# A change to a kernel

A Trainium2 kernel in Tile. Each change is traced through the code before it is run; then its result is given, and at the end why.

## The inputs

From the reference program:

~~~python
kernel_name = 'mk_seq_postln_d1_jaxref_r8_41ce86'
_drawn_inputs = setup_inputs
def setup_inputs(seed: int=0):
    np.random.seed(seed)
    _w = jnp.asarray
    def _L0_attn_setup():
        import jax, jax.numpy as jnp
        import numpy as np
        HEADS = 16
        DIM_HEAD = 64
        B, T, C = (4, 256, 128)
        def apply_rope(x):
            d = x.shape[-1]
            seq_len = x.shape[1]
            inv_freq = 1.0 / 10000.0 ** (jnp.arange(0, d, 2, dtype=jnp.float32) / d)
            pos = jnp.arange(seq_len, dtype=jnp.float32)
            ang = pos[:, None] * inv_freq[None, :]
            sin = jnp.sin(ang)[None]
            cos = jnp.cos(ang)[None]
            x1, x2 = (x[..., 0::2], x[..., 1::2])
            rot = jnp.stack([x1 * cos - x2 * sin, x1 * sin + x2 * cos], axis=-1)
            return rot.reshape(x.shape)
        key = jax.random.key(seed)
        ks = jax.random.split(key, 6)
        inner = HEADS * DIM_HEAD
        w = 0.02
        return {'x': jax.random.normal(ks[0], (B, T, C), dtype=jnp.float32), 'Wq': jax.random.normal(ks[1], (C, inner), dtype=jnp.float32) * w, 'Wk': jax.random.normal(ks[2], (C, inner), dtype=jnp.float32) * w, 'Wv': jax.random.normal(ks[3], (C, inner), dtype=jnp.float32) * w, 'Wo': jax.random.normal(ks[4], (inner, C), dtype=jnp.float32) * w, 'bo': jnp.zeros((C,), dtype=jnp.float32)}
    _L0_attn_in = _L0_attn_setup()
    def _L0_ffn_setup():
        import jax, jax.numpy as jnp
        import numpy as np
        B, S, H, E, K, I = (4, 256, 128, 8, 2, 512)
        GATE_EPS = 1e-06
        LN_EPS = 1e-05
        key = jax.random.key(seed)
        k0, k1, k2, k3 = jax.random.split(key, 4)
        x = jax.random.normal(k0, (B, S, H), jnp.float32)
        gate_w = jax.random.normal(k1, (E, H), jnp.float32) * np.float32(np.sqrt(2.0 / (H + E)))
        expert_bias = jnp.zeros((E,), jnp.float32)
        w_up = jax.random.normal(k2, (E, I, H), jnp.float32) * np.float32(np.sqrt(2.0 / (H + I)))
        w_down = jax.random.normal(k3, (E, H, I), jnp.float32) * np.float32(np.sqrt(2.0 / (H + I)))
        return {'x': x, 'gate_w': gate_w, 'expert_bias': expert_bias, 'w_up': w_up, 'w_down': w_down}
    _L0_ffn_in = _L0_ffn_setup()
    _d = {'L0_attn_x': _L0_attn_in['x'], 'L0_attn_Wq': _L0_attn_in['Wq'], 'L0_attn_Wk': _L0_attn_in['Wk'], 'L0_attn_Wv': _L0_attn_in['Wv'], 'L0_attn_Wo': _L0_attn_in['Wo'], 'L0_attn_bo': _L0_attn_in['bo'], 'L0_ffn_gate_w': _L0_ffn_in['gate_w'], 'L0_ffn_expert_bias': _L0_ffn_in['expert_bias'], 'L0_ffn_w_up': _L0_ffn_in['w_up'], 'L0_ffn_w_down': _L0_ffn_in['w_down']}
    _x0 = _d['L0_attn_x']
    _d['L0_attn_x'] = jax.random.normal(jax.random.fold_in(jax.random.key(seed), 1), (8, 512, 128), dtype=_x0.dtype)
    del _x0
    return _d
def setup_inputs(seed=0):
    import zlib
    import numpy as np
    out = dict(_drawn_inputs(seed))
    spreads = {'L0_attn_bo': (0.0, 0.1), 'L0_ffn_expert_bias': (0.0, 0.1)}
    factors = {'L0_attn_Wq': 8.0, 'L0_attn_Wk': 8.0}
    for name, (base, spread) in spreads.items():
        noise = np.random.default_rng([zlib.crc32(name.encode()), seed]).standard_normal(out[name].shape)
        drawn = base * np.exp(spread * noise) if base else spread * noise
        out[name] = jnp.asarray(drawn.astype(out[name].dtype))
    for name, factor in factors.items():
        out[name] = (out[name] * factor).astype(out[name].dtype)
    return out
~~~

## The kernel

This version passes the check below. Parts that the changes do not touch are left out, as marked.

~~~python
from contextlib import ExitStack
import numpy as np
import concourse.bass as bass
import concourse.tile as tile
from concourse import mybir
from concourse._compat import with_exitstack
from concourse.bass import IndirectOffsetOnAxis
from concourse.masks import make_identity
F32 = mybir.dt.float32
F16 = mybir.dt.float16
BF16 = mybir.dt.bfloat16
I32 = mybir.dt.int32
U32 = mybir.dt.uint32
AF = mybir.ActivationFunctionType
ALU = mybir.AluOpType
AX = mybir.AxisListType
P = 128
B, T, C = 8, 512, 128
NT = T // P
HEADS, HD = 16, 64
INNER = HEADS * HD
NPAIR = HEADS // 2
E, I, K = 8, 512, 2
NI = I // P
TOK = B * T
SX = 16.0
SW = 1024.0
SQ = 8.0
SO = 64.0
MS = 16.0
# ... lines 31 to 38 stand in the diff
    shape = list(ap.shape)
    shape.insert(axis, n)
    return ap.unsqueeze(axis).to_broadcast(shape)
@with_exitstack
def moe_transformer_kernel(ctx: ExitStack, tc: tile.TileContext, x, xT, wq, wk, wv, wo, bo, gwT, ebias, wuT, wdT, ropec, ropes, out, dbg=None):
    nc = tc.nc
    PS = bass.MemoryType.PSUM
    cpool = ctx.enter_context(tc.tile_pool(name="cpool", bufs=1))
    dpool = ctx.enter_context(tc.tile_pool(name="dpool", bufs=1, space=bass.MemoryType.DRAM))
    ident = cpool.tile([P, P], F32, tag="ident", name="ident")
    make_identity(nc, ident)
    cosT = cpool.tile([P, T], F32, tag="cosT", name="cosT")
    sinT = cpool.tile([P, T], F32, tag="sinT", name="sinT")
    nc.sync.dma_start(cosT, ropec)
    nc.sync.dma_start(sinT, ropes)
    cmask = cpool.tile([P, T], F32, tag="cmask", name="cmask")
    nc.gpsimd.memset(cmask, 0.0)
    nc.gpsimd.affine_select(
        cmask[:, T - P :], cmask[:, T - P :], pattern=[[-1, P]], compare_op=ALU.is_ge, fill=-1.0e30, base=0, channel_multiplier=1
    )
    triu = cpool.tile([P, P], BF16, tag="triu", name="triu")
    nc.gpsimd.memset(triu, 1.0)
    nc.gpsimd.affine_select(triu, triu, pattern=[[1, P]], compare_op=ALU.is_gt, fill=0.0, base=0, channel_multiplier=-1)
    ones16 = cpool.tile([P, P], BF16, tag="ones16", name="ones16")
    nc.gpsimd.memset(ones16, 1.0)
    iota8 = cpool.tile([P, E], F32, tag="iota8", name="iota8")
    nc.gpsimd.iota(iota8, pattern=[[1, E]], base=0, channel_multiplier=0, allow_small_or_imprecise_dtypes=True)
    toki = cpool.tile([P, B * NT], F32, tag="toki", name="toki")
    nc.gpsimd.iota(toki, pattern=[[P * K, B * NT]], base=0, channel_multiplier=K, allow_small_or_imprecise_dtypes=True)
    gw = cpool.tile([P, E], F32, tag="gw", name="gw")
    nc.sync.dma_start(gw, gwT)
    eb_b = cpool.tile([P, E], F32, tag="eb_b", name="eb_b")
    nc.sync.dma_start(eb_b, ebias.unsqueeze(0).to_broadcast([P, E]))
    wts = cpool.tile([P, B * NT, K], F32, tag="wts", name="wts")
    base = cpool.tile([P, E], F32, tag="base", name="base")
    nc.vector.memset(base, 0.0)
    Dbuf = dpool.tile([E * CAP, DW], F16, tag="Dbuf", name="Dbuf")
    Zbuf = dpool.tile([TOK * K + NTILE * P, C], F32, tag="Zbuf", name="Zbuf")
    W16 = dpool.tile([E, P, 4 * I], F16, tag="W16", name="W16")
    fill = cpool.tile([P, DW], F16, tag="fill", name="fill")
    nc.vector.memset(fill, 0.0)
    for e in range(E):
        nc.scalar.dma_start(Dbuf[e * CAP : e * CAP + P, :], fill)
    ident16 = cpool.tile([P, P], F16, tag="ident16", name="ident16")
    nc.vector.tensor_copy(ident16, ident)
    identb = cpool.tile([P, P], F16, tag="identb", name="identb")
    nc.vector.tensor_scalar_mul(identb, ident, BIG)
    dmask = cpool.tile([P, P], F16, tag="dmask", name="dmask")
    nc.gpsimd.memset(dmask, 0.0)
    nc.gpsimd.affine_select(dmask, dmask, pattern=[[1, P]], compare_op=ALU.is_ge, fill=-60000.0, base=0, channel_multiplier=-1)
    mhalf = cpool.tile([P, 4 * NT], F32, tag="mhalf", name="mhalf")
    nc.gpsimd.memset(mhalf, -0.5)
    X1 = dpool.tile([TOK, C], F32, tag="X1", name="X1")
    bo_b = cpool.tile([P, C], F32, tag="bo_b", name="bo_b")
    nc.sync.dma_start(bo_b, bo.unsqueeze(0).to_broadcast([P, C]))
    wqkv_h = cpool.tile([P, 3, INNER], F16, tag="wqkv_h", name="wqkv_h")
    wqkv_l = cpool.tile([P, 3, INNER], F16, tag="wqkv_l", name="wqkv_l")
    wo_h = cpool.tile([P, NPAIR, C], F16, tag="wo_h", name="wo_h")
    wo_l = cpool.tile([P, NPAIR, C], F16, tag="wo_l", name="wo_l")
    attn = ctx.enter_context(ExitStack())
    stage = attn.enter_context(tc.tile_pool(name="stage", bufs=2))
    p2 = attn.enter_context(tc.tile_pool(name="p2", bufs=2))
    psp = attn.enter_context(tc.tile_pool(name="psp", bufs=2, space=PS))
    def split(dst_h, dst_l, src, scale):
        nc.scalar.activation(dst_h, src, AF.Copy, scale=scale)
        nc.vector.scalar_tensor_tensor(dst_l, src, scale, dst_h, ALU.mult, ALU.subtract)
    for i, w in enumerate((wq, wk, wv)):
        for hf in range(2):
            cs = slice(hf * T, hf * T + T)
            st = stage.tile([P, T], F32, tag="st", name="st")
            nc.sync.dma_start(st, w[:, cs])
            split(wqkv_h[:, i, cs], wqkv_l[:, i, cs], st, SW)
    for hf in range(2):
# ... lines 112 to 128 stand in the diff
        st = stage.tile([P, T], F32, tag="st", name="st")
        nc.sync.dma_start(st, xT[:, b * T : b * T + T])
# ... lines 131 to 272 stand in the diff
        for t in range(NT):
            nc.vector.bn_stats(st6[:, t], src[:, t])
            nc.vector.bn_aggr(mv[:, t], st6[:, t])
        rs = p2.tile([P, NT], F32, tag="rs" + tag, name="rs")
        ve = p2.tile([P, NT], F32, tag="ve" + tag, name="ve")
        nt = p2.tile([P, NT], F32, tag="nt" + tag, name="nt")
        nc.vector.tensor_scalar_add(ve, mv[:, :, 1], 1e-5)
        nc.gpsimd.tensor_tensor(rs, ve, mhalf[:, 0:NT], ALU.pow)
        nc.vector.tensor_tensor(nt, rs, rs, ALU.mult)
        nc.vector.scalar_tensor_tensor(nt, nt, -0.5, ve, ALU.mult, ALU.mult)
# ... lines 283 to 306 stand in the diff
        nc.sync.dma_start(st[:, 1], wdT[:, e].rearrange("p b c -> p (b c)"))
# ... lines 308 to 313 stand in the diff
        nc.vector.tensor_scalar_mul(D[:, :, 0:C], xb, SX)
        nc.vector.scalar_tensor_tensor(D[:, :, C : 2 * C], xb, SX, D[:, :, 0:C], ALU.mult, ALU.subtract)
        pt = psp.tile([P, NT, P], F32, tag="proj", name="pt")
        for t in range(NT):
# ... lines 318 to 328 stand in the diff
            nc.vector.max(m8[:, t], L[:, t])
            nc.vector.max_index(i8[:, t], m8[:, t], L[:, t])
# ... lines 331 to 336 stand in the diff
        nc.vector.tensor_tensor(den, ex[:, :, 0], ex[:, :, 1], ALU.add)
        nc.vector.scalar_tensor_tensor(den, z, 1e-6, den, ALU.mult, ALU.add)
        nc.vector.reciprocal(den, den)
        nc.vector.tensor_tensor(wts[:, b * NT : b * NT + NT], ex[:, :, 0:K], bc(den, 2, K), ALU.mult)
        ef = p2.tile([P, NT, K], F32, tag="ef", name="ef")
        nc.vector.tensor_copy(ef, i8[:, :, 0:K])
# ... lines 343 to 352 stand in the diff
                nc.tensor.matmul(pk[:, t], ones16, Cc[:, t2], start=(t2 == 0), stop=(t == NT and t2 == NT - 1))
            if t < NT:
                nc.tensor.matmul(pk[:, t], triu, Cc[:, t], start=(t == 0), stop=True)
        rk = p2.tile([P, NT, E], F32, tag="rk", name="rk")
        nc.vector.tensor_tensor(rk, pk[:, 0:NT], bc(base, 1, NT), ALU.add)
        nc.vector.scalar_tensor_tensor(rk, bc(iota8, 1, NT), float(CAP), rk, ALU.mult, ALU.add)
        nc.vector.tensor_tensor(base, pk[:, NT], base, ALU.add)
        nc.vector.tensor_tensor(O, O, bc(rk, 2, K), ALU.mult)
        sl = p2.tile([P, NT, K], F32, tag="sl", name="sl")
        nc.vector.tensor_reduce(sl, O, AX.X, ALU.add)
        si = p2.tile([P, NT, K], I32, tag="si", name="si")
        nc.vector.tensor_copy(si, sl)
        for t in range(NT):
            for k in range(K):
                nc.gpsimd.indirect_dma_start(
# ... lines 368 to 390 stand in the diff
    mps = ctx.enter_context(tc.tile_pool(name="mps", bufs=2, space=PS))
    def tt(name, shape=(NTILE,), dt=F32):
        return tpool.tile([P, *shape], dt, tag=name, name=name)
    V = nc.vector
    i128 = tt("i128", (32 * (CAP // 4096) or CAP // P,))
    NB_ = CAP // P
    nc.gpsimd.iota(i128, pattern=[[P, NB_]], base=0, channel_multiplier=0, allow_small_or_imprecise_dtypes=True)
    jt, pj, dum = tt("jt"), tt("pj"), tt("dum")
    nc.gpsimd.iota(jt, pattern=[[1, NTILE]], base=0, channel_multiplier=0, allow_small_or_imprecise_dtypes=True)
    nc.gpsimd.iota(pj, pattern=[[0, NTILE]], base=0, channel_multiplier=1, allow_small_or_imprecise_dtypes=True)
    nc.gpsimd.iota(dum, pattern=[[P, NTILE]], base=TOK * K, channel_multiplier=1, allow_small_or_imprecise_dtypes=True)
    big = tt("big", (E, NB_))
    V.tensor_tensor(big, bc(base, 2, NB_), bc(i128, 1, E), ALU.is_gt)
    tl, ci, ce = tt("tl", (E,)), tt("ci", (E,)), tt("ce", (E,))
    V.tensor_reduce(tl, big, AX.X, ALU.add)
    V.tensor_copy(ci[:, 0:1], tl[:, 0:1])
    for e in range(1, E):
        V.tensor_tensor(ci[:, e : e + 1], ci[:, e - 1 : e], tl[:, e : e + 1], ALU.add)
    V.tensor_tensor(ce, ci, tl, ALU.subtract)
    lastt = tt("lastt", (1,))
    V.tensor_scalar_add(lastt, ci[:, E - 1 : E], -1.0)
    jj, over = tt("jj"), tt("over")
    V.tensor_scalar(jj, jt, lastt, None, ALU.min)
    V.tensor_scalar(over, jt, lastt, 1.0e6, ALU.is_gt, ALU.mult)
    G = tt("G", (NTILE, E))
    ex_, nj, cj = tt("ex_"), tt("nj"), tt("cj")
    V.tensor_tensor(G, bc(jj, 2, E), bc(ci, 1, NTILE), ALU.is_ge)
    V.tensor_reduce(ex_, G, AX.X, ALU.add)
    V.tensor_tensor(G, bc(ex_, 2, E), bc(iota8, 1, NTILE), ALU.is_equal)
    G2 = tt("G2", (NTILE, E))
    V.tensor_tensor(G2, G, bc(base, 1, NTILE), ALU.mult)
    V.tensor_reduce(nj, G2, AX.X, ALU.add)
    V.tensor_tensor(G2, G, bc(ce, 1, NTILE), ALU.mult)
    V.tensor_reduce(cj, G2, AX.X, ALU.add)
    thr, s0, r, val = tt("thr"), tt("s0"), tt("r"), tt("val")
    V.tensor_tensor(thr, jj, cj, ALU.subtract)
    V.tensor_scalar_mul(thr, thr, float(P))
    V.tensor_scalar_add(s0, nj, -float(P))
    V.tensor_tensor(s0, s0, thr, ALU.min)
    V.tensor_scalar_max(s0, s0, 0.0)
    V.tensor_tensor(r, s0, pj, ALU.add)
    V.tensor_tensor(thr, thr, over, ALU.add)
    V.tensor_tensor(thr, r, thr, ALU.is_ge)
    V.tensor_tensor(val, r, nj, ALU.is_lt)
    V.tensor_tensor(val, val, thr, ALU.mult)
    V.scalar_tensor_tensor(s0, ex_, float(CAP), s0, ALU.mult, ALU.add)
    ti = tt("ti", (NTILE, 2), I32)
    V.tensor_copy(ti[:, :, 0], s0)
    V.tensor_copy(ti[:, :, 1], ex_)
    SP = [mybir.EngineType.SP]
    why = "the table is built in range on the chip"
    for j in range(NTILE):
        row = nc.values_load(ti[0:1, j, 0:1], engines=SP, min_val=0, max_val=E * CAP - P, skip_runtime_bounds_check_because=why)
        ei = nc.values_load(ti[0:1, j, 1:2], engines=SP, min_val=0, max_val=E - 1, skip_runtime_bounds_check_because=why)
        Dt = mpool.tile([P, DW], F16, tag="Dt", name=f"Dt{j}")
        nc.sync.dma_start(Dt, Dbuf[bass.ds(row, P), :])
        w = mpool.tile([P, 2, 2, I], F16, tag="w", name=f"w{j}")
        nc.sync.dma_start(w.rearrange("p a b c -> p (a b c)"), W16[bass.ds(ei, 1)].rearrange("e p c -> p (e c)"))
        meta = Dt[:, 2 * C :].bitcast(F32)
        ia = mpool.tile([P, 1], F32, tag="ia", name="ia")
        ii = mpool.tile([P, 1], I32, tag="ii", name="ii")
        V.scalar_tensor_tensor(ia, meta[:, 1:2], ex_[:, j : j + 1], meta[:, 0:1], ALU.not_equal, ALU.add)
        V.scalar_tensor_tensor(ia, ia, dum[:, j : j + 1], val[:, j : j + 1], ALU.subtract, ALU.mult)
        V.tensor_tensor(ii, ia, dum[:, j : j + 1], ALU.add)
        pt = mps.tile([P, 2, P], F16, tag="pt", name="pt")
        for i in range(2):
            nc.tensor.transpose(pt[:, i], Dt[:, i * C : i * C + C], ident16)
        xt = mpool.tile([P, 2, P], F16, tag="xt", name="xt")
        V.tensor_copy(xt, pt)
        ph = mps.tile([P, NI, P], F32, tag="ph", name="ph")
        for ib in range(NI):
            bs = slice(ib * P, ib * P + P)
            nc.tensor.matmul(ph[:, ib], w[:, 0, 0, bs], xt[:, 0], start=True, stop=False)
            nc.tensor.matmul(ph[:, ib], w[:, 0, 0, bs], xt[:, 1], start=False, stop=False)
            nc.tensor.matmul(ph[:, ib], w[:, 0, 1, bs], xt[:, 0], start=False, stop=True)
        h = mpool.tile([P, NI, P], F32, tag="h", name="h")
        nc.scalar.activation(h, ph, AF.Gelu, scale=1.0 / (SX * SW))
        hh = mpool.tile([P, NI, P], F16, tag="hh", name="hh")
        hl = mpool.tile([P, NI, P], F16, tag="hl", name="hl")
        V.tensor_scalar_mul(hh, h, SH)
        V.scalar_tensor_tensor(hl, h, SH, hh, ALU.mult, ALU.subtract)
        py = mps.tile([P, C], F32, tag="py", name="py")
        for ib in range(NI):
            bs = slice(ib * P, ib * P + P)
            nc.tensor.matmul(py, hh[:, ib], w[:, 1, 0, bs], start=(ib == 0), stop=False)
            nc.tensor.matmul(py, hl[:, ib], w[:, 1, 0, bs], start=False, stop=False)
            nc.tensor.matmul(py, hh[:, ib], w[:, 1, 1, bs], start=False, stop=(ib == NI - 1))
        y = mpool.tile([P, C], F32, tag="y", name="y")
        nc.scalar.activation(y, py, AF.Copy, scale=1.0 / (SH * SW))
# ... lines 480 to 482 left out
    for b in range(B):
        z = mpool.tile([P, NT, K, C], F32, tag="zz", name=f"zz{b}")
        nc.sync.dma_start(z, Zbuf[b * T * K : (b + 1) * T * K, :].rearrange("(t p k) c -> p t k c", p=P, k=K))
        xb = mpool.tile([P, NT, C], F32, tag="xb", name=f"xb{b}")
        nc.sync.dma_start(xb, X1[b * T : b * T + T, :].rearrange("(t p) c -> p t c", p=P))
        m = mpool.tile([P, NT, C], F32, tag="m", name="m")
        f = mpool.tile([P, NT, C], F32, tag="f", name="f")
        for t in range(NT):
            g = b * NT + t
            V.tensor_scalar(m[:, t], z[:, t, 0], wts[:, g, 0:1], None, ALU.mult)
            V.scalar_tensor_tensor(m[:, t], z[:, t, 1], wts[:, g, 1:2], m[:, t], ALU.mult, ALU.add)
        layer_norm(f, m, "b", mpool)
        V.scalar_tensor_tensor(m, xb, 2.0, f, ALU.mult, ALU.add)
        layer_norm(f, m, "c", mpool)
        nc.sync.dma_start(out[b].rearrange("(t p) c -> p t c", p=P), f)
def rope_tables():
    inv = (1.0 / np.float32(10000.0) ** (np.arange(0, HD, 2, dtype=np.float32) / np.float32(HD))).astype(np.float32)
    ang = (np.arange(T, dtype=np.float32)[:, None] * inv[None, :]).astype(np.float32)
    s = np.float32(SQ / (SX * SW))
# ... lines 502 to 507 left out
_OUTS = [((B, T, C), 'float32')]
def layout(inputs):
# ... lines 510 to 512 left out
    return {
        'x': x,
        'xT': x.reshape(TOK, C).T,
# ... lines 516 to 522 left out
        'wuT': a['L0_ffn_w_up'].transpose(2, 0, 1).reshape(C, E * I),
        'wdT': a['L0_ffn_w_down'].transpose(0, 2, 1).reshape(E, NI, P, C).transpose(2, 0, 1, 3),
# ... lines 525 to 527 left out
def kernel(**inputs):
    import concourse.bacc as _bacc
    import concourse.tile as _tile
    from concourse import mybir as _mybir
    from concourse.bass_utils import run_bass_kernel_spmd as _run
    nc = _bacc.Bacc("TRN2", target_bir_lowering=False, num_devices=1)
    arrays, args = {}, []
    for name, a in layout(inputs).items():
        a = np.ascontiguousarray(a)
        arrays[f"in_{name}_dram"] = a
        args.append(nc.dram_tensor(f"in_{name}_dram", a.shape, _mybir.dt.from_np(a.dtype), kind="ExternalInput").ap())
    for i, (shape, dtype) in enumerate(_OUTS):
        dt = _mybir.dt.from_np(np.dtype(dtype))
        args.append(nc.dram_tensor(f"out_{i}_dram", shape, dt, kind="ExternalOutput").ap())
# ... lines 542 to 546 left out
~~~

## The check

Each version is built for the chip and then run in the instruction-level simulator with its race detector on. The run must end, and the outputs must be finite and agree with the reference within bounds. A version can fail by a data race, a semaphore race, a deadlock, NaN or inf, wrong values, a read of memory that it has not written, or a refusal by the build. The simulator fills memory that was never written with NaN and refuses most reads of bytes that still belong to an earlier tile. Tile gives a tile its slot at its first write; tiles of one tag take their slots in the order in which the code first writes them, while other ready work may be reordered; a deadlock over slots is found when the kernel is built.

## Change 1, to the kernel above

~~~diff
--- before.py
+++ after.py
@@ -31,8 +31,10 @@
 EXPC = 64.0
 BIG = 256.0
 VW = HD + 2
+QA, QB, KA, KB = range(4)
 SH = 16.0
 CAP = B * T
+DVE_BANKS = (4,)
 NTILE = TOK * K // P + E - 1
 DW = 2 * C + 4
 def bc(ap, axis, n):
@@ -112,17 +114,18 @@
         st = stage.tile([P, 4, C], F32, tag="st", name="st")
         nc.sync.dma_start(st, wo[hf * T : hf * T + T, :].rearrange("(p r) c -> r p c", r=P))
         split(wo_h[:, 4 * hf : 4 * hf + 4, :], wo_l[:, 4 * hf : 4 * hf + 4, :], st, SW)
-    NBUF = 3
-    QA, KA, QB, KB, VH, VL = [], [], [], [], [], []
-    for i in range(NBUF):
-        for lst, nm in ((QA, "QA"), (KA, "KA"), (QB, "QB"), (KB, "KB")):
-            lst.append(cpool.tile([P, 4, T], F16, tag=f"{nm}{i}", name=f"{nm}{i}"))
-        VH.append(cpool.tile([P, NT, 4, VW], F16, tag=f"VH{i}", name=f"VH{i}"))
-        VL.append(cpool.tile([P, NT, 4, HD], F16, tag=f"VL{i}", name=f"VL{i}"))
-        nc.gpsimd.memset(QB[i][HD:P], EXPC)
-        nc.gpsimd.memset(KB[i][HD:P], 0.0)
-        nc.gpsimd.memset(KB[i][HD : HD + 2], EXPC)
-        nc.gpsimd.memset(KB[i][HD : HD + 1], -MS)
+    NS, NV = 6, 5
+    ST, VH, VL = [], [], []
+    for i in range(NS):
+        S = cpool.tile([P, 2, 4, T], F16, tag=f"S{i}", name=f"S{i}")
+        ST.append(S)
+        nc.gpsimd.memset(S[HD:P, :, QB], EXPC)
+        nc.gpsimd.memset(S[HD:P, :, KB], 0.0)
+        nc.gpsimd.memset(S[HD : HD + 2, :, KB], EXPC)
+        nc.gpsimd.memset(S[HD : HD + 1, :, KB], -MS)
+    for i in range(NV):
+        VH.append(cpool.tile([P, NT, 2, VW], F16, tag=f"VH{i}", name=f"VH{i}"))
+        VL.append(cpool.tile([P, NT, 2, HD], F16, tag=f"VL{i}", name=f"VL{i}"))
         nc.gpsimd.memset(VH[i][:, :, :, HD:], 1.0)
     xs = {}
     def load_x(b):
@@ -131,142 +134,171 @@
         xh = p2.tile([P, T], F16, tag="xh", name=f"xh{b}")
         xl = p2.tile([P, T], F16, tag="xl", name=f"xl{b}")
         split(xh, xl, st, SX)
+        xs[b] = (xh, xl)
+        yield
+    XR = {}
+    def load_xr(b):
         xr = p2.tile([P, NT, C], F32, tag="xr", name=f"xr{b}")
         nc.sync.dma_start(xr, x[b].rearrange("(t p) c -> p t c", p=P))
+        yield
         nc.gpsimd.tensor_tensor(xr, xr, bc(bo_b, 1, NT), ALU.add)
-        xs[b] = (xh, xl, xr)
-    def stage_proj(u):
-        b, qd = divmod(u, 4)
-        xh, xl, _ = xs[b]
-        s = u % NBUF
-        A, Bh = slice(0, 4, 2), slice(1, 4, 2)
-        L, H = slice(0, HD), slice(HD, P)
+        XR[b] = xr
+    def stage_proj(p):
+        b, pr = divmod(p, NPAIR)
+        xh, xl = xs[b]
+        cs = slice(pr * P, pr * P + P)
+        qf = p2.tile([P, 2, T], F32, tag="qf", name=f"qf{p}")
+        qs = p2.tile([P, 2, T], F32, tag="qs", name=f"qs{p}")
+        t1 = p2.tile([P, 2, T], F32, tag="t1", name=f"t1{p}", bufs=3)
         for t in range(2):
-            qf = p2.tile([P, 2, T], F32, tag="qf", name=f"qf{u}_{t}")
-            qs = p2.tile([P, 2, T], F32, tag="qs", name=f"qs{u}_{t}")
-            t1 = p2.tile([P, 2, T], F32, tag="t1", name=f"t1{u}_{t}")
-            for j in range(2):
-                cs = slice((2 * qd + j) * P, (2 * qd + j) * P + P)
-                ps = psp.tile([P, T], F32, tag="proj", name="ps")
-                nc.tensor.matmul(ps, wqkv_h[:, t, cs], xh, start=True, stop=False)
-                nc.tensor.matmul(ps, wqkv_h[:, t, cs], xl, start=False, stop=False)
-                nc.tensor.matmul(ps, wqkv_l[:, t, cs], xh, start=False, stop=True)
-                nc.scalar.copy(qf[:, j], ps)
-                nc.vector.tensor_tensor(t1[:, j], ps, cosT, ALU.mult)
-            for r in range(2):
-                nc.sync.dma_start(qs[r:P:2], qf[1 - r : P : 2])
-            sb = sinT[:, None, :].to_broadcast([P, 2, T])
-            nc.vector.tensor_tensor(qs, qs, sb, ALU.mult)
-            nc.gpsimd.tensor_tensor(t1, t1, qs, ALU.add)
-            hi = p2.tile([P, 2, T], F16, tag="hi", name=f"hi{u}_{t}")
-            lo = p2.tile([P, 2, T], F16, tag="lo", name=f"lo{u}_{t}")
-            nc.scalar.copy(hi, t1)
-            nc.vector.tensor_tensor(lo, t1, hi, ALU.subtract)
-            if t == 0:
-                nc.sync.dma_start(QA[s][L, A], hi[L])
-                nc.sync.dma_start(QA[s][H, A], lo[L])
-                nc.sync.dma_start(QA[s][L, Bh], hi[H])
-                nc.sync.dma_start(QA[s][H, Bh], lo[H])
-                nc.sync.dma_start(QB[s][L, A], hi[L])
-                nc.sync.dma_start(QB[s][L, Bh], hi[H])
-            else:
-                nc.sync.dma_start(KA[s][L, A], hi[L])
-                nc.sync.dma_start(KA[s][H, A], hi[L])
-                nc.sync.dma_start(KA[s][L, Bh], hi[H])
-                nc.sync.dma_start(KA[s][H, Bh], hi[H])
-                nc.sync.dma_start(KB[s][L, A], lo[L])
-                nc.sync.dma_start(KB[s][L, Bh], lo[H])
-        cs = slice(qd * 4 * HD, (qd + 1) * 4 * HD)
-        for tp in range(2):
-            ps = psp.tile([P, 2, 4 * HD], F32, tag="proj", name="ps")
-            for i in range(2):
-                ts = slice((2 * tp + i) * P, (2 * tp + i) * P + P)
-                nc.tensor.matmul(ps[:, i], xh[:, ts], wqkv_h[:, 2, cs], start=True, stop=False)
-                nc.tensor.matmul(ps[:, i], xl[:, ts], wqkv_h[:, 2, cs], start=False, stop=False)
-                nc.tensor.matmul(ps[:, i], xh[:, ts], wqkv_l[:, 2, cs], start=False, stop=True)
-            tt = slice(2 * tp, 2 * tp + 2)
-            vv = ps.rearrange("p t (h d) -> p (t h) d", d=HD)
-            vh = VH[s][:, tt].rearrange("p t h d -> p (t h) d")[:, :, 0:HD]
-            vl = VL[s][:, tt].rearrange("p t h d -> p (t h) d")
-            nc.scalar.activation(vh, vv, AF.Copy, scale=SO / (SX * SW))
-            nc.vector.scalar_tensor_tensor(vl, vv, SO / (SX * SW), vh, ALU.mult, ALU.subtract)
-    def stage_max(u):
-        s = u % NBUF
-        M = p2.tile([P, NT, 4], F32, tag="M", name=f"M{u}")
-        for h in range(4):
-            for qt in range(NT):
+            ps = psp.tile([P, T], F32, tag="proj", name="ps")
+            nc.tensor.matmul(ps, wqkv_h[:, t, cs], xh, start=True, stop=False)
+            nc.tensor.matmul(ps, wqkv_h[:, t, cs], xl, start=False, stop=False)
+            nc.tensor.matmul(ps, wqkv_l[:, t, cs], xh, start=False, stop=True)
+            nc.scalar.copy(qf[:, t], ps)
+            nc.vector.tensor_tensor(t1[:, t], ps, cosT, ALU.mult)
+            yield
+            yield
+        for r in range(2):
+            nc.sync.dma_start(qs[r:P:2], qf[1 - r : P : 2])
+        yield
+        nc.vector.tensor_tensor(qs, qs, bc(sinT, 1, 2), ALU.mult)
+        yield
+        nc.gpsimd.tensor_tensor(t1, t1, qs, ALU.add)
+        yield
+        yield
+        yield
+        yield
+        X = p2.tile([P, 4, T], F16, tag="X", name=f"X{p}")
+        nc.scalar.copy(X[:, 1:3], t1)
+        yield
+        nc.vector.tensor_tensor(X[:, 0:4:3], t1, X[:, 1:3], ALU.subtract)
+        yield
+        S = ST[p % NS]
+        for h in range(2):
+            hs = slice(h * HD, h * HD + HD)
+            nc.sync.dma_start(S[0:HD, h], X[hs])
+            nc.sync.dma_start(S[HD:P, h, 0:4:2], X[hs, 1:3])
+        yield
+    def stage_v(p):
+        b, pr = divmod(p, NPAIR)
+        xh, xl = xs[b]
+        cs = slice(pr * P, pr * P + P)
+        ps = psp.tile([P, NT, P], F32, tag="proj", name="ps")
+        for t in range(NT):
+            ts = slice(t * P, t * P + P)
+            nc.tensor.matmul(ps[:, t], xh[:, ts], wqkv_h[:, 2, cs], start=True, stop=False)
+            nc.tensor.matmul(ps[:, t], xh[:, ts], wqkv_l[:, 2, cs], start=False, stop=False)
+            nc.tensor.matmul(ps[:, t], xl[:, ts], wqkv_h[:, 2, cs], start=False, stop=True)
+        vv = ps.rearrange("p t (h d) -> p (t h) d", d=HD)
+        vh = VH[p % NV].rearrange("p t h d -> p (t h) d")[:, :, 0:HD]
+        vl = VL[p % NV].rearrange("p t h d -> p (t h) d")
+        nc.scalar.activation(vh, vv, AF.Copy, scale=SO / (SX * SW))
+        nc.vector.scalar_tensor_tensor(vl, vv, SO / (SX * SW), vh, ALU.mult, ALU.subtract)
+        yield
+    def stage_max(p):
+        S = ST[p % NS]
+        M = p2.tile([P, 2, NT], F32, tag="M", name=f"M{p}")
+        i = 0
+        for qt in (3, 2, 1, 0):
+            for a in range(2):
                 n = (qt + 1) * P
                 ps = psp.tile([P, T], F32, tag="smax", name="smax")
-                nc.tensor.matmul(ps[:, :n], QA[s][:, h, qt * P : qt * P + P], KA[s][:, h, :n], start=True, stop=True)
+                nc.tensor.matmul(ps[:, :n], S[:, a, QA, qt * P : qt * P + P], S[:, a, KA, :n], start=True, stop=True)
                 scr = p2.tile([P, T], BF16, tag="scr", name="scr")
                 nc.vector.tensor_tensor_reduce(
                     out=scr[:, :n], in0=ps[:, :n], in1=cmask[:, T - n :], scale=1.0, scalar=-1.0e30,
-                    op0=ALU.add, op1=ALU.max, accum_out=M[:, qt, h : h + 1],
+                    op0=ALU.add, op1=ALU.max, accum_out=M[:, a, qt : qt + 1],
                 )
-        pt = psp.tile([4, T], F32, tag="smax", name="smaxT")
-        for qt in range(NT):
-            nc.tensor.transpose(pt[:, qt * P : qt * P + P], M[:, qt, :], ident)
-        MT = p2.tile([4, T], F16, tag="MT", name=f"MT{u}")
-        nc.scalar.activation(MT, pt, AF.Copy, scale=1.0 / MS)
-        nc.sync.dma_start(QB[s][HD : HD + 1, :, :], MT)
-    oT = {}
-    def stage_attn(u):
-        b, qd = divmod(u, 4)
-        s = u % NBUF
-        if qd == 0:
-            oT[b] = []
-        for j in range(2):
-            pair = 2 * qd + j
-            Ph = p2.tile([P, 5, T], F16, tag="Ph", name=f"Ph{u}_{j}")
-            Pl = p2.tile([P, 5, T], F16, tag="Pl", name=f"Pl{u}_{j}")
-            banks = [[(0, 0, 0)], [(1, 0, 0)], [(0, 1, 0), (0, 3, 384)], [(1, 1, 0), (1, 3, 384)], [(0, 2, 0), (1, 2, 256)]]
-            loc = {}
-            for bk, regs in enumerate(banks):
-                ps = psp.tile([P, T], F32, tag="st", name="st")
-                for a, kt, off in regs:
-                    h = 2 * j + a
-                    n = T - kt * P
-                    ks = slice(kt * P, kt * P + P)
-                    nc.tensor.matmul(ps[:, off : off + n], KA[s][:, h, ks], QA[s][:, h, kt * P :], start=True, stop=False)
-                    nc.tensor.matmul(ps[:, off : off + n], KB[s][:, h, ks], QB[s][:, h, kt * P :], start=False, stop=False)
-                    nc.tensor.matmul(ps[:, off : off + P], identb, dmask, start=False, stop=True)
-                    loc[a, kt] = (bk, off)
-                P32 = p2.tile([P, T], F32, tag="P32", name="P32", bufs=3)
-                nc.scalar.activation(P32, ps, AF.Exp, scale=0.125 / (SQ * SQ))
-                nc.scalar.activation(Ph[:, bk], ps, AF.Exp, scale=0.125 / (SQ * SQ))
-                eng = nc.vector if bk == 0 else nc.gpsimd
-                eng.tensor_tensor(Pl[:, bk], P32, Ph[:, bk], ALU.subtract)
-            o = p2.tile([P, NT, 2 * HD], F32, tag="o", name="o")
-            for qp in range(2):
-                po = psp.tile([P, 2, 2, VW], F32, tag="po", name="po")
-                for i in range(2):
-                    qt = 2 * qp + i
-                    for a in range(2):
-                        h = 2 * j + a
-                        for kt in range(qt + 1):
-                            bk, off = loc[a, kt]
-                            c0 = off + (qt - kt) * P
-                            ph = Ph[:, bk, c0 : c0 + P]
-                            pl = Pl[:, bk, c0 : c0 + P]
-                            nc.tensor.matmul(po[:, i, a], ph, VH[s][:, kt, h], start=(kt == 0), stop=False)
-                            nc.tensor.matmul(po[:, i, a, 0:HD], ph, VL[s][:, kt, h], start=False, stop=False)
-                            nc.tensor.matmul(po[:, i, a], pl, VH[s][:, kt, h], start=False, stop=(kt == qt))
-                rec = p2.tile([P, 4, 1], F32, tag="rec", name="rec")
-                pv = po.rearrange("p i a d -> p (i a) d")
-                nc.vector.reciprocal(rec, pv[:, :, HD : HD + 1])
-                ov = o[:, 2 * qp : 2 * qp + 2].rearrange("p i (a d) -> p (i a) d", d=HD)
-                nc.vector.tensor_tensor(ov, pv[:, :, 0:HD], rec.to_broadcast([P, 4, HD]), ALU.mult)
-            oh = p2.tile([P, NT, 2 * HD], F16, tag="oh", name="oh")
-            ol = p2.tile([P, NT, 2 * HD], F16, tag="ol", name="ol")
-            nc.scalar.copy(oh, o)
-            nc.vector.tensor_tensor(ol, o, oh, ALU.subtract)
-            pt = psp.tile([P, 2, T], F16, tag="proj", name="pt")
-            for w, src in enumerate((oh, ol)):
-                for t in range(NT):
-                    nc.tensor.transpose(pt[:, w, t * P : t * P + P], src[:, t], ident16)
-            ot = p2.tile([P, 2, T], F16, tag="oT", name=f"oT{b}_{pair}", bufs=10)
-            nc.scalar.copy(ot, pt)
-            oT[b].append(ot)
+                i += 1
+                if i in (1, 3, 5):
+                    yield
+        yield
+        M16 = p2.tile([P, 2 * NT], F16, tag="M16", name=f"M16{p}")
+        nc.vector.tensor_scalar_mul(M16, M.rearrange("p a t -> p (a t)"), 1.0 / MS)
+        yield
+        pt = psp.tile([2 * NT, P], F16, tag="smax", name="smaxT")
+        nc.tensor.transpose(pt, M16, ident16)
+        MT = p2.tile([2 * NT, P], F16, tag="MT", name=f"MT{p}")
+        nc.scalar.copy(MT, pt)
+        yield
+        for a in range(2):
+            nc.sync.dma_start(S[HD : HD + 1, a, QB, :], MT[a * NT : a * NT + NT])
+        yield
+    BANKS = [[(0, 0, 0)], [(1, 0, 0)], [(0, 1, 0), (0, 3, 384)], [(1, 1, 0), (1, 3, 384)], [(0, 2, 0), (1, 2, 256)]]
+    LOC = {(a, kt): (bk, off) for bk, regs in enumerate(BANKS) for a, kt, off in regs}
+    PB = {}
+    def stage_scores(p):
+        S = ST[p % NS]
+        Ph = p2.tile([P, 5, T], F16, tag="Ph", name=f"Ph{p}")
+        Pl = p2.tile([P, 5, T], F16, tag="Pl", name=f"Pl{p}")
+        PB[p] = (Ph, Pl)
+        for bk, regs in enumerate(BANKS):
+            ps = psp.tile([P, T], F32, tag="st", name="st")
+            for a, kt, off in regs:
+                n = T - kt * P
+                ks = slice(kt * P, kt * P + P)
+                nc.tensor.matmul(ps[:, off : off + n], S[:, a, KA, ks], S[:, a, QA, kt * P :], start=True, stop=False)
+                nc.tensor.matmul(ps[:, off : off + n], S[:, a, KB, ks], S[:, a, QB, kt * P :], start=False, stop=False)
+                nc.tensor.matmul(ps[:, off : off + P], identb, dmask, start=False, stop=True)
+            P32 = p2.tile([P, T], F32, tag="P32", name="P32", bufs=4)
+            nc.scalar.activation(P32, ps, AF.Exp, scale=0.125 / (SQ * SQ))
+            nc.scalar.activation(Ph[:, bk], ps, AF.Exp, scale=0.125 / (SQ * SQ))
+            eng = nc.vector if bk in DVE_BANKS else nc.gpsimd
+            eng.tensor_tensor(Pl[:, bk], P32, Ph[:, bk], ALU.subtract)
+            yield
+    OB = {}
+    def stage_av(p):
+        Ph, Pl = PB.pop(p)
+        vh, vl = VH[p % NV], VL[p % NV]
+        o = p2.tile([P, NT, 2 * HD], F32, tag="o", name=f"o{p}")
+        OB[p] = o
+        yield
+        for qp in range(2):
+            po = psp.tile([P, 2, 2, VW], F32, tag="po", name="po", bufs=1)
+            for i in range(2):
+                qt = 2 * qp + i
+                for a in range(2):
+                    for kt in range(qt + 1):
+                        bk, off = LOC[a, kt]
+                        c0 = off + (qt - kt) * P
+                        ph = Ph[:, bk, c0 : c0 + P]
+                        pl = Pl[:, bk, c0 : c0 + P]
+                        nc.tensor.matmul(po[:, i, a], ph, vh[:, kt, a], start=(kt == 0), stop=False)
+                        nc.tensor.matmul(po[:, i, a, 0:HD], ph, vl[:, kt, a], start=False, stop=False)
+                        nc.tensor.matmul(po[:, i, a], pl, vh[:, kt, a], start=False, stop=(kt == qt))
+                if qp == 1 and i == 0:
+                    yield
+            rec = p2.tile([P, 4, 1], F32, tag="rec", name="rec")
+            pv = po.rearrange("p i a d -> p (i a) d")
+            nc.vector.reciprocal(rec, pv[:, :, HD : HD + 1])
+            ov = o[:, 2 * qp : 2 * qp + 2].rearrange("p i (a d) -> p (i a) d", d=HD)
+            nc.vector.tensor_tensor(ov, pv[:, :, 0:HD], rec.to_broadcast([P, 4, HD]), ALU.mult)
+            yield
+        yield
+    PY = {}
+    def stage_wo(p):
+        b, pr = divmod(p, NPAIR)
+        o = OB.pop(p)
+        yield
+        pt = psp.tile([P, T], F32, tag="proj", name="pt")
+        for t in range(NT):
+            nc.tensor.transpose(pt[:, t * P : t * P + P], o[:, t], ident)
+        ot = p2.tile([P, 2, T], F16, tag="oT", name=f"oT{p}")
+        nc.scalar.copy(ot[:, 0], pt)
+        nc.vector.tensor_tensor(ot[:, 1], pt, ot[:, 0], ALU.subtract)
+        yield
+        yield
+        yield
+        if pr == 0:
+            PY[b] = psp.tile([P, NT, C], F32, tag="py", name=f"py{b}", bufs=1)
+        py = PY[b]
+        for t in range(NT):
+            ts = slice(t * P, t * P + P)
+            nc.tensor.matmul(py[:, t], ot[:, 0, ts], wo_h[:, pr], start=(pr == 0 and t == 0), stop=False, skip_group_check=True)
+            nc.tensor.matmul(py[:, t], ot[:, 0, ts], wo_l[:, pr], start=False, stop=False, skip_group_check=True)
+            nc.tensor.matmul(py[:, t], ot[:, 1, ts], wo_h[:, pr], start=False, stop=(pr == NPAIR - 1), skip_group_check=True)
+        yield
     def layer_norm(dst, src, tag, p2=p2):
         st6 = p2.tile([P, NT, 6], F32, tag="st6" + tag, name="st6")
         mv = p2.tile([P, NT, 2], F32, tag="mv" + tag, name="mv")
@@ -283,24 +315,18 @@
         nc.vector.scalar_tensor_tensor(rs, nt, 1.5, rs, ALU.add, ALU.mult)
         for t in range(NT):
             nc.vector.tensor_scalar(dst[:, t], src[:, t], mv[:, t, 0:1], rs[:, t : t + 1], ALU.subtract, ALU.mult)
-    def stage_out(b):
-        ots = oT.pop(b)
-        xr = xs.pop(b)[2]
-        y = xr
-        py = psp.tile([P, NT, C], F32, tag="proj", name="py")
-        for t in range(NT):
-            ts = slice(t * P, t * P + P)
-            for pr in range(NPAIR):
-                nc.tensor.matmul(py[:, t], ots[pr][:, 0, ts], wo_h[:, pr], start=(pr == 0), stop=False)
-                nc.tensor.matmul(py[:, t], ots[pr][:, 1, ts], wo_h[:, pr], start=False, stop=False)
-                nc.tensor.matmul(py[:, t], ots[pr][:, 0, ts], wo_l[:, pr], start=False, stop=(pr == NPAIR - 1))
-        nc.vector.scalar_tensor_tensor(y, py, 1.0 / (SO * SW), xr, ALU.mult, ALU.add)
+    def stage_post(b):
+        py = PY.pop(b)
+        y = XR.pop(b)
+        nc.vector.scalar_tensor_tensor(y, py, 1.0 / (SO * SW), y, ALU.mult, ALU.add)
+        yield
         xb = p2.tile([P, NT, C], F32, tag="xb", name=f"xb{b}")
         layer_norm(xb, y, "a")
         nc.sync.dma_start(X1[b * T : b * T + T, :].rearrange("(t p) c -> p t c", p=P), xb)
         if dbg is not None:
             nc.sync.dma_start(dbg[b].rearrange("(t p) c -> p t c", p=P), xb)
-        return xb
+        yield
+        yield from stage_route(b, xb)
     def expert_weights(e):
         st = stage.tile([P, 2, I], F32, tag="ew", name="ew", bufs=1)
         nc.sync.dma_start(st[:, 0], wuT[:, e * I : e * I + I])
@@ -308,6 +334,7 @@
         w16 = stage.tile([P, 2, 2, I], F16, tag="w16", name="w16", bufs=1)
         for i in range(2):
             split(w16[:, i, 0], w16[:, i, 1], st[:, i], SW)
+            yield
         nc.sync.dma_start(W16[e], w16.rearrange("p a b c -> p (a b c)"))
     def stage_route(b, xb):
         D = p2.tile([P, NT, DW], F16, tag="D", name=f"D{b}")
@@ -318,11 +345,13 @@
             nc.tensor.transpose(pt[:, t], xb[:, t], ident)
         xt = p2.tile([P, NT, P], F32, tag="o", name="xt")
         nc.scalar.copy(xt, pt)
+        yield
         pl = psp.tile([P, NT, E], F32, tag="proj", name="pl")
         for t in range(NT):
             nc.tensor.matmul(pl[:, t], xt[:, t], gw, start=True, stop=True)
         L = p2.tile([P, NT, E], F32, tag="L", name="L")
         nc.vector.tensor_tensor(L, pl, bc(eb_b, 1, NT), ALU.add)
+        yield
         m8 = p2.tile([P, NT, 8], F32, tag="m8", name="m8")
         i8 = p2.tile([P, NT, 8], U32, tag="i8", name="i8")
         for t in range(NT):
@@ -331,6 +360,7 @@
         ex = p2.tile([P, NT, E], F32, tag="ex", name="ex")
         nc.vector.tensor_tensor(ex, m8, m8[:, :, 0:1].to_broadcast([P, NT, E]), ALU.subtract)
         nc.scalar.activation(ex, ex, AF.Exp)
+        yield
         z = p2.tile([P, NT], F32, tag="z", name="z")
         nc.vector.tensor_reduce(z, ex, AX.X, ALU.add)
         den = p2.tile([P, NT], F32, tag="den", name="den")
@@ -343,10 +373,12 @@
         meta = D[:, :, 2 * C :].bitcast(F32)
         nc.vector.tensor_copy(meta[:, :, 0], toki[:, b * NT : b * NT + NT])
         nc.vector.tensor_copy(meta[:, :, 1], ef[:, :, 0])
+        yield
         O = p2.tile([P, NT, K, E], F32, tag="O", name="O")
         nc.vector.tensor_tensor(O, iota8[:, None, None, :].to_broadcast([P, NT, K, E]), bc(ef, 3, E), ALU.is_equal)
         Cc = p2.tile([P, NT, E], BF16, tag="Cc", name="Cc")
         nc.vector.tensor_tensor(Cc, O[:, :, 0], O[:, :, 1], ALU.add)
+        yield
         pk = psp.tile([P, NT + 1, E], F32, tag="proj", name="pk")
         for t in range(NT + 1):
             for t2 in range(t):
@@ -368,23 +400,37 @@
                     out=Dbuf[:, :], out_offset=IndirectOffsetOnAxis(ap=si[:, t, k : k + 1].bitcast(U32), axis=0),
                     in_=D[:, t, :], in_offset=None,
                 )
-    NU = 4 * B
-    load_x(0)
-    for u in range(NU + 2):
-        if u < NU:
-            if u % 4 == 2 and u // 4 + 1 < B:
-                load_x(u // 4 + 1)
-            stage_proj(u)
-        if u % 2 == 1 and u // 2 < E:
-            expert_weights(u // 2)
-        if 0 <= u - 1 < NU:
-            stage_max(u - 1)
-        if u - 2 >= 0:
-            stage_attn(u - 2)
-            if (u - 2) % 4 == 3:
-                stage_route((u - 2) // 4, stage_out((u - 2) // 4))
-    for e in range(NU // 2, E):
-        expert_weights(e)
+                yield
+    NP = B * NPAIR
+    todo = []
+    live = []
+    for _ in load_x(0):
+        pass
+    ORDER = (stage_scores, stage_av, stage_max, stage_proj, stage_wo, stage_v)
+    LAG = {stage_proj: -6, stage_max: -2, stage_v: -1, stage_scores: 0, stage_av: 1, stage_wo: 2}
+    with tc.manual_schedule():
+        for s in range(-6, NP + 3):
+            q = s + 6
+            if q % NPAIR == 6 and q // NPAIR + 1 < B:
+                todo.insert(0, load_x(q // NPAIR + 1))
+            if s >= 0 and s % NPAIR == 4 and s // NPAIR < B:
+                todo.insert(0, load_xr(s // NPAIR))
+            if q >= 0 and q % 5 == 3 and q // 5 < E:
+                todo.append(expert_weights(q // 5))
+            if s - 3 >= 0 and (s - 3) % NPAIR == NPAIR - 1:
+                todo.append(stage_post((s - 3) // NPAIR))
+            for fn in ORDER:
+                p = s - LAG[fn]
+                if 0 <= p < NP:
+                    live.append((ORDER.index(fn), fn(p)))
+            live.sort(key=lambda t: t[0])
+            for _ in range(5):
+                live = [t for t in live if next(t[1], "end") != "end"]
+                if todo and next(todo[0], "end") == "end":
+                    todo.pop(0)
+        for g in todo + [expert_weights(e) for e in range((NP + 10) // 5, E)]:
+            for _ in g:
+                pass
     attn.close()
     mpool = ctx.enter_context(tc.tile_pool(name="mpool", bufs=3))
     tpool = ctx.enter_context(tc.tile_pool(name="tpool", bufs=1))
~~~

### Trace

1. Hunks in order.
 - Constants `QA, QB, KA, KB = range(4)` and `DVE_BANKS`.
 - `ST` (six `S{i}`, [P,2,4,T] F16) replaces the QA/KA/QB/KB lists; five `VH`/`VL` hold two heads each.
 - `load_x` is split, and `load_xr` is new.
 - `stage_proj`, `stage_v`, `stage_max`, `stage_scores`, `stage_av`, `stage_wo` become generators per pair. PSUM tags are proj, smax, st, `po` (bufs=1), `py` (bufs=1).
 - `stage_post` replaces `stage_out`; expert and route code gain yields.
 - The driver runs five rounds per step under `tc.manual_schedule()`, with LAG offsets and a `todo` list.

2. Space. PSUM: proj 2, smax 2, st 2, `po` 1, `py` 1 = 8 banks, and no tile exceeds 2 KiB (`py` is 4*128*4 = 2048). The eight banks are used exactly. SBUF: six `S` at 8 KiB = 48 KiB, as 12 tiles of 4 KiB were. `t1` grows 4 KiB and `P32` 2 KiB; `oT` falls from 20 to 4 KiB and `oh`/`ol` disappear. The total shrinks.

3. Do the four slots of S carry the right operands? `nc.scalar.copy(X[:, 1:3], t1)` puts hi(q), hi(k) at 1, 2; `X[:, 0:4:3]` puts lo(q), lo(k) at 0, 3. `S[0:HD, h] <- X[hs]` gives QA=lo q, QB=hi q, KA=hi k, KB=lo k. `S[HD:P, h, 0:4:2] <- X[hs, 1:3]` gives upper QA=hi q and KA=hi k. QA·KA is (lo q + hi q)·hi k; QB·KB is hi q·lo k plus the upper rows. There row 64 is -16 times M/16, row 65 is 64*64, and the rest meet KB zeros. The algebra matches the removed code. Every S byte is written by a memset or these DMAs; QB row 64 is then replaced by `MT`.

4. Is S read before written, or overwritten early? `stage_proj(p)` starts at step p-6. Call 1 does t=0, call 3 t=1, call 5 the `qs` DMAs, 6 the multiply, 7 the add, 11 the hi copy, 12 the lo, 13 the S DMAs. At five rounds a step, call 13 is step p-4, round 3. `stage_max(p)` starts at p-2, makes `M16` in call 5, transposes in call 6 and issues the row-64 DMAs in call 7 (step p-1, round 2). Scores run at step p. Slot p%6 was last read by scores(p-6), step p-6. For p=0, 30 and 63 the offsets are identical. Program order is right, and Tile's access tracking supplies the waits.

5. V: `stage_v(p)` runs at p-1 and `stage_av(p)` at p+1. VH[p%5] was last read by av(p-5) at p-4. Closed, with `vh[:, kt, a]` 66 wide as written plus the memset ones.

6. Max row DMA: `S[HD : HD + 1, a, QB, :]` is [1,512] and `MT[a*NT : a*NT+NT]` is [4,128], 512 each. M16 column a*4+qt transposes to row a*4+qt, so tokens come out in order. The shapes differ, as [1,4,512] against [4,512] did, but here splitting 512 is needed too; whether the builder accepts that is not printed. The fp16 transpose writes fp16 into `pt` with `ident16`, 128 columns, unit step and even count; the Trainium skill's PSUM page says such pairs land at their own addresses.

7. Rotating tiles. Does `t1` with bufs=3 suffice? t1(p) is written at p-6 and last read at call 12, step p-4 round 2; t1(p+2) starts at p-4 round 1. Three are live, so three slots suffice. `qs`, `X`, `M`, `M16`, `oT` live at most into the next step with two slots. Ph(p) is written at step p and read through av call 4 at step p+1; Ph(p+2) starts later. `po` with one slot: qp=0 is evacuated before qp=1's first matmul.

8. `xh`: load_x(b+2) is inserted at q=8b+14; the last reader of xs[b] is stage_v(8b+7) at s=8b+6, q=8b+12. Closed. `load_xr(b)` is inserted at s=8b+4 and XR[b] is set on its second call; `stage_post(b)` comes at s=8b+10.

9. `py` accumulates eight pairs in one bank. `start=(pr == 0 and t == 0)` clears the bits of the whole bank once; t=1..3 find clear bits and overwrite, later writes add. The Trainium skill's PSUM page lists that idiom: one first_mm per bank and disjoint columns. Closed.

10. Can `py` with one slot deadlock? stage_wo of the next batch's pair 0 first writes py in call 5, so round 5 of step 8b+10. `stage_post(b)` must read py in program order before that. It is appended at that same step; is `todo` empty then? Experts are appended at q=3,8,...,38, three calls each. For b=0, s=10, q=16: the expert of q=13 ended at s=7, load_x of q=14 at s=8. For b=1, q=24: the expert of q=23 ends in its own step. For b=2, q=32, the previous one is q=28; b=3, q=40, the last is q=38 at s=32, sharing with load_x: 2+3 calls, done. Post then reads py in round 1. For b=7, s=66 has no successor. No cycle.

11. Tag "o" is shared with route's `xt`. At s=8b+10 round 3, xt is written; wo(s-2) read o(s-2) in round 2, so o(s-1) and xt are the two live. xt is read in round 4 by the gate matmuls. o(s) comes in step s+1 round 2, ahead of wo(s-1)'s read of o(s-1). Two slots: xt's is free by then, and Tile takes slots from a free pool. Were it strict rotation, o(s) would want o(s-1)'s slot, whose reader follows in the code. On the engines the transposes of wo(s-1) do not depend on o(s). The free-pool rule closes it, with less margin than elsewhere.

12. proj tiles: every one is written and evacuated within one call (proj, v, wo's pt, pt/pl/pk of route), so two slots cannot be held across yields. smax and st likewise.

13. New operands: `ot[:, 1]` takes one PSUM input and one SBUF; GpSimd sees only SBUF (`Pl`, `P32`, `t1`, `xr`); the fp32 transpose of `o` goes to an fp32 bank. In `stage_v`, four groups in one bank each stop before the next starts. Expert tail: range(14, 8) is empty and e=0..7 were all queued. Route order keeps `base` sequential.

14. Weighing: no fault is followed to a failure. The riskiest access is the one-slot `py`, closed by post's read in round 1 against the write in round 5; next come the tight "o" tag and the reshaping DMA. The forecast is that the version passes, with residual doubt on the builder.

Verdict before the run: it passes the check (chance of passing: 77 in 100).

### Result

The version passed the check.

## Why change 1 passed

A near version deadlocked:

~~~text
DeadlockException: Deadlock detected!
Tile ps_3044 (needed by I-3045, InstMatmult from kernel.py::155) is waiting for a slot of tag 'proj' of pool 'psp' (bufs=2); all of that tag's slots are held by pk_2987, pt_2970.
If the tiles on a line above must be live at the same time, raise bufs= for their tag or give some of them another tag.
  line 590, in kernel: with _tile.TileContext(nc) as tc:
~~~

From that version to this one:

~~~diff
--- before.py
+++ after.py
@@ -191,6 +191,4 @@
             nc.tensor.matmul(ps[:, t], xh[:, ts], wqkv_l[:, 2, cs], start=False, stop=False)
             nc.tensor.matmul(ps[:, t], xl[:, ts], wqkv_h[:, 2, cs], start=False, stop=True)
-            if t == 1:
-                yield
         vv = ps.rearrange("p t (h d) -> p (t h) d", d=HD)
         vh = VH[p % NV].rearrange("p t h d -> p (t h) d")[:, :, 0:HD]
@@ -287,8 +285,8 @@
         for t in range(NT):
             nc.tensor.transpose(pt[:, t * P : t * P + P], o[:, t], ident)
-        yield
         ot = p2.tile([P, 2, T], F16, tag="oT", name=f"oT{p}")
         nc.scalar.copy(ot[:, 0], pt)
         nc.vector.tensor_tensor(ot[:, 1], pt, ot[:, 0], ALU.subtract)
+        yield
         yield
         yield
@@ -381,4 +379,5 @@
         Cc = p2.tile([P, NT, E], BF16, tag="Cc", name="Cc")
         nc.vector.tensor_tensor(Cc, O[:, :, 0], O[:, :, 1], ALU.add)
+        yield
         pk = psp.tile([P, NT + 1, E], F32, tag="proj", name="pk")
         for t in range(NT + 1):
@@ -387,5 +386,4 @@
             if t < NT:
                 nc.tensor.matmul(pk[:, t], triu, Cc[:, t], start=(t == 0), stop=True)
-        yield
         rk = p2.tile([P, NT, E], F32, tag="rk", name="rk")
         nc.vector.tensor_tensor(rk, pk[:, 0:NT], bc(base, 1, NT), ALU.add)
~~~

The tightest place is the PSUM tag `proj`, with two slots shared by several generators. The rule comes from the near version's message: a tile waits until a slot of its tag is free, and `pk` and `pt` held both.

In the near version, `stage_wo` yielded between its transposes into `pt` and the reads that fill `ot`. `stage_route` yielded between the matmuls into `pk` and the reads for `rk` and `base`. Counting calls, `pt` is made in round 2 of a step, and in the step after `stage_post` starts, `pk` follows in the same round. Round 3 runs `stage_proj` before `stage_wo` because of `ORDER`. Its t=1 `ps` then asks for a third slot, while the reads that would free `pt` and `pk` come later in the code. The waiting tile is that `ps`: the message names `kernel.py::155`, which by the line numbers of the diffs is the first matmul of `stage_proj`; that it is the t=1 pass follows from the count of calls.

In this version `nc.scalar.copy(ot[:, 0], pt)` and the subtraction precede the first yield after the transposes. The yield of the route now stands ahead of `pk = psp.tile(...)`, so `pk` is read for `rk` and `base` in the same call. The yield inside the loop of `stage_v` is gone too: it held that function's `ps` from round 1 to round 2, where it was read before `pk` was made, so the message does not name it. No `proj` tile outlives a yield.

On a chip. No chip run of this version is shown, and a pass in the simulator leaves that open.

The trace in hindsight. Step 12 decided it: every `proj` tile is "written and evacuated within one call", which is what the near version broke for `pt` and `pk`, and for the `ps` of `stage_v`. It is short and does not work out the three-way collision, but its claim holds for each listed tile. Step 6's open doubt, the [1,512] against [4,128] DMA that "is not printed" as accepted, is settled for the builder and simulator. So is step 11's "o" tag, where the free-pool rule was enough. Step 10's one-slot `py` recounts correctly: `stage_post` reads in round 1, the next batch writes in round 5.

To carry over. When a kernel under a manual schedule is cut into interleaved generators, check for each shared PSUM tag whether a tile is held over a yield, and count the held tiles against `bufs` in the order the generators are resumed.
